# A change to a kernel

A Trainium2 kernel in raw Bass. Each change is traced through the code before it is run; then its result is given, and at the end why.

## The inputs

From the reference program:

~~~python
kernel_name = 'mk_adaln_attn_ffn_d1_seqx_r4_091a1c'
~~~

The reference program's inputs, by name, type and shape:

~~~text
x: float32 [32, 64, 1024]
itok_B_8_3872: int32 [32]
itok_B_0_15: int32 [32]
L0_cond_log_dt: float32 [64]
L0_cond_C: float32 [64, 64, 2]
L0_cond_log_A_real: float32 [64, 64]
L0_cond_A_imag: float32 [64, 64]
L0_cond_D: float32 [64]
L0_attn_Wq: float32 [1024, 1024]
L0_attn_Wk: float32 [256, 1024]
L0_attn_Wv: float32 [256, 1024]
L0_attn_Wo: float32 [1024, 1024]
L0_cond2_weights: float32 [16, 64, 64]
L0_ffn_W_base: float32 [1024, 1024]
L0_ffn_gate_W: float32 [8, 1024]
L0_ffn_A: float32 [8, 8, 1024]
L0_ffn_B: float32 [8, 1024, 8]
~~~

## The kernel

This version passes the check below. Parts that the changes do not touch are left out, as marked.

~~~python
from contextlib import ExitStack
import concourse.bass as bass
import numpy as np
from concourse import mybir
F32 = mybir.dt.float32
F32R = mybir.dt.float32r
I32 = mybir.dt.int32
U32 = mybir.dt.uint32
ALU = mybir.AluOpType
ACT = mybir.ActivationFunctionType
AX_X = mybir.AxisListType.X
P = 128
NB, S, L = 32, 64, 1024
TOK = NB * S
NJ = L // P
NMODE = 64
HD, NKV, REP = 32, 8, 4
NG = NKV // 4
NQT = NG * REP
NPAIR = NB // 2
NE, RANK = 8, 8
NPROJ = NE + NE * RANK
NBASE = NPROJ + L
JOINT = [(0, 256), (256, 676), (676, NBASE)]
NCOND = 16
SCALING = 2.0
HB = 32
HGRP = 8
NHG = S // HGRP
HALF = P // 2
GP = HGRP // 2
KROW = P - 1 + L
ROUND = 12582912.0
SIN_SCALE = 6.283184
TWO_PI = 2.0 * np.pi
def _short(v, bits):
    m, e = np.frexp(v)
    return float(np.ldexp(np.round(m * 2.0 ** bits), int(e) - bits))
PI_A = 6.28125
PI_B = _short(TWO_PI - PI_A, 11)
PI_C = float(TWO_PI - PI_A - PI_B)
CONSTS = {}
def _layout(*fields):
    at = 0
    for name, n in fields:
        CONSTS[name] = (at, n)
        at += n
    return at
NCONST = _layout(("ident", P), ("cos", S), ("sin", S), ("causal", S), ("pos", NJ), ("step", HB),
# ... lines 50 to 52 left out
    def put(name, v):
        at, n = CONSTS[name]
        t[:, at:at + n] = v
# ... lines 56 to 75 left out
def across(ap, n):
    return ap.unsqueeze(1).to_broadcast([ap.shape[0], n, ap.shape[1]])
def along(ap, n):
    return ap.unsqueeze(2).to_broadcast([ap.shape[0], ap.shape[1], n])
def build(nc, x_conv, x_nat, lens, cond, modes, d_skip,
          w_qk, w_v, w_o, w_cond, w_ffn, w_b, consts, out):
    ctx = ExitStack()
    with ctx:
        def sb(name, shape, dt=F32, stack=ctx):
            return stack.enter_context(nc.sbuf_tensor(name, shape, dt))
        def signal(name):
            return ctx.enter_context(nc.semaphore(name))
        def signals(name, ring):
            return [signal(f"{name}{i}") for i in range(ring)]
        kpad = nc.dram_tensor("kpad", [S, KROW + 1], F32, kind="Internal")
        k_dram = nc.dram_tensor("k_rows", [NG, P, TOK], F32, kind="Internal").ap()
        q_dram = nc.dram_tensor("q_rows", [NB, P, NQT, S], F32, kind="Internal").ap()
        v_dram = nc.dram_tensor("v_rows", [TOK, NKV * HD], F32, kind="Internal").ap()
        x1_dram = nc.dram_tensor("x1_scratch", [TOK, L], F32, kind="Internal").ap()
        ps = ctx.enter_context(nc.psum_tensor("ps", [P, 8, 512], F32))
        cst = sb("cst", [P, NCONST])
        def C(name):
            at, n = CONSTS[name]
            return cst[:, at:at + n]
        s12 = ExitStack()
        y = [sb(f"y_{n}", [P, NJ, NB, S], F32R, s12) for n in ("hi", "lo")]
        WR = 3
        W_FIRST = 6
# ... lines 104 to 106 left out
        TR = 3
        toep = sb("toep", [P, TR, L + HALF], F32, s1)
        XH, XR = 2, 2
# ... lines 110 to 118 left out
        GC = HGRP * HB
# ... lines 120 to 126 left out
        RR = 2
        rot = sb("rot", [P, RR, 512], F32, s2)
        rc = sb("rc", [P, RR, 512], F32, s2)
        SR = 3
# ... lines 131 to 133 left out
        VR = 4
        vc = sb("vc", [P, VR, 2, 2, 4 * HD], F32, s2)
        CR = 3
# ... lines 137 to 144 left out
        def fill(stack, name, upto):
            n = upto - sum(used.get(stack, []))
            take(stack, name, [P, n])
        def take(stack, name, shape, dt=F32):
            used.setdefault(stack, []).append(int(np.prod(shape[1:])))
            return sb(name, shape, dt, stack)
        Y_END = 2 * NJ * NB * S
        W_PART = WR * NJ * P
        ROPE_AT = Y_END + 3 * W_PART
        Q_AT = ROPE_AT + (2 * RR + SR) * 512
        QTOK = TOK // 4
        y_cols = [p[:].rearrange("p j b s -> p j (b s)") for p in y]
        def wo(part, t):
            return y_cols[part][:, 2 * (t % 4):2 * (t % 4) + 2, t // 4 * QTOK:(t // 4 + 1) * QTOK]
# ... lines 159 to 162 left out
        def wo_raw(t):
            return raw_cols[:, 2 * (t % 4):2 * (t % 4) + 2, t // 4 * QTOK:(t // 4 + 1) * QTOK]
        def ot(part, i):
            return y_cols[part][:, 2 * (i % 2):2 * (i % 2) + 2, 2 * QTOK:3 * QTOK]
        s3 = ExitStack()
        def spare(name, part, j, shape):
            fill(s3, f"before_{name}", (part * NJ + j) * 4 * QTOK + 2 * QTOK)
            return take(s3, name, shape)
# ... lines 171 to 182 left out
        WB_EARLY = 6
        wb_late = [take(s4, f"wb_{t}", [P, 2, NBASE], F32R) for t in range(WB_EARLY, NJ)]
        fill(s4, "rest_of_y_hi", Y_END // 2)
        NH = NE * RANK
# ... lines 187 to 196 left out
        WB_FREE = 4
# ... lines 198 to 238 left out
        pe_s, v_sc, v_max, g_sub, a_exp, v_sum, v_rec, g_prob = [signal(n) for n in (
            "pe_s", "v_sc", "v_max", "g_sub", "a_exp", "v_sum", "v_rec", "g_prob")]
        v_pt, pe_o, a_othi, v_otlo, pe_y, a_pr, g_x1 = [signal(n) for n in (
            "v_pt", "pe_o", "a_othi", "v_otlo", "pe_y", "a_pr", "g_x1")]
# ... lines 243 to 250 left out
        def bank(n):
            return ps[:, n, :]
        PASSES = ((0, 0), (0, 1), (1, 0))
        names64 = ("dt", "ar", "rho", "rho32", "th", "k", "r", "vr", "v32", "e1", "tanh", "sh", "ch",
                   "cm1", "nr", "ni", "den", "t0", "t1", "t2", "gr", "gi", "cr", "ci")
        def M(name):
            return t64[:, names64.index(name), :]
        LOGDT, LOGA, AIM, CRE, CIM = (prm[:, i, :] for i in range(5))
        def load_parameters(sp):
            for half in (slice(0, NMODE), slice(NMODE, P)):
                sp.dma_start(prm[half, :, :], modes).then_inc(ld_prm, 16)
            sp.dma_start(cst[:], consts).then_inc(ld_cst, 16)
            load_x_conv(sp, 0)
            sp.wait_ge(g_zero, 2)
            sp.dma_start(kpad.ap()[:, 0:P - 1], zeros).then_inc(st_zero, 16)
            skip = d_skip.rearrange("(a g u k) -> k a g u", a=1, u=2, k=GP)
            for k in range(GP):
                sp.dma_start(d_at[k * HB:k * HB + 1, :, :], skip[k], allow_slow_non_contiguous=True).then_inc(ld_d, 16)
            sp.dma_start(len_i[:], lens.partition_broadcast(P)).then_inc(ld_len, 16)
        def decay_rates(act):
            act.wait_ge(ld_prm, 16 * 2)
            act.activation(M("dt"), LOGDT, ACT.Exp).then_inc(a_set, 1)
            act.activation(M("ar"), LOGA, ACT.Exp).then_inc(a_set, 1)
            act.wait_ge(v_rho, 1)
            act.activation(M("e1"), M("rho"), ACT.Exp).then_inc(a_set, 1)
            act.activation(M("tanh"), M("rho"), ACT.Tanh, scale=0.5).then_inc(a_set, 1)
        def magnitudes(act, g):
            for i in range(2):
                act.wait_ge(g_mag, 2 * g + i + 1)
                act.activation(mg[:, i, :], mg[:, i, :], ACT.Exp).then_inc(a_mag, 1)
        def sines(act, g):
            act.wait_ge(v_round, 3 * (g + 1))
            for i in range(3):
                act.activation(rn[:, i, :], rn[:, i, :], ACT.Sin, scale=-SIN_SCALE,
                                          bias=C("off_rad")[:, i:i + 1]).then_inc(a_sin, 1)
        def first_magnitudes_and_sines(act):
            magnitudes(act, 0)
            act.wait_ge(v_ang, 1)
            act.wait_ge(ld_cst, 16)
            act.activation(M("sh"), M("r"), ACT.Sin, scale=0.5).then_inc(a_set, 1)
            act.activation(M("ch"), M("r"), ACT.Sin, scale=0.4999998, bias=C("half_pi")).then_inc(a_set, 1)
            sines(act, 0)
        def exponents(gp, g):
            if 2 * g > 0:
                gp.wait_ge(v_tab, 2 * g)
            hs = slice(g * HGRP, (g + 1) * HGRP)
            for i, r in enumerate(("rho32", "rho")):
                gp.tensor_tensor(mg[:, i, :].rearrange("p (h s) -> p h s", s=HB), along(M(r)[:, hs], HB),
                                            across(C("step"), HGRP), ALU.mult).then_inc(g_mag, 1)
        def first_exponents(gp):
            gp.memset(zeros, 0.0).then_inc(g_zero, 1)
            gp.memset(d_at[:], 0.0).then_inc(g_zero, 1)
            gp.wait_ge(ld_cst, 16)
            gp.wait_ge(v_rho, 1)
            exponents(gp, 0)
        def chain(v, ins):
            ins.then_inc(v_set, 1)
            chain.n += 1
            if chain.n > 0:
                v.wait_ge(v_set, chain.n)
        chain.n = 0
        def phase_rates(v):
            v.wait_ge(a_set, 2)
            chain(v, v.tensor_scalar(M("ar"), M("ar"), -1.0, None, ALU.mult))
            chain(v, v.tensor_tensor(M("rho"), M("ar"), M("dt"), ALU.mult))
            v.tensor_scalar(M("rho32"), M("rho"), float(HB), None, ALU.mult).then_inc(v_rho, 1)
            chain(v, v.tensor_tensor(M("th"), AIM, M("dt"), ALU.mult))
            chain(v, v.tensor_scalar(M("k"), M("th"), 1.0 / TWO_PI, ROUND, ALU.mult, ALU.add))
# ... lines 319 to 324 left out
            chain(v, v.tensor_scalar(M("t1"), M("t0"), ROUND, None, ALU.subtract))
            v.scalar_tensor_tensor(M("v32"), M("vr"), float(HB), M("t1"), ALU.mult, ALU.subtract).then_inc(v_ang, 1)
            v.wait_ge(v_ang, 1)
        def phases(v, g):
            hs = slice(g * HGRP, (g + 1) * HGRP)
            for i, r in enumerate(("v32", "vr")):
                v.tensor_tensor(ph[:, i, :].rearrange("p (h s) -> p h s", s=HB), along(M(r)[:, hs], HB),
                                          across(C("step"), HGRP), ALU.mult).then_inc(v_ph, 1)
            v.wait_ge(v_ph, 5 * g + 2)
            for i, part in enumerate((0, 0, 1)):
                v.tensor_scalar(rn[:, i, :], ph[:, part, :], C("off")[:, i:i + 1], ROUND, ALU.add, ALU.add).then_inc(v_ph, 1)
            v.wait_ge(v_ph, 5 * g + 5)
            for i, part in enumerate((0, 0, 1)):
                v.scalar_tensor_tensor(rn[:, i, :], rn[:, i, :], ROUND, ph[:, part, :],
                                                    ALU.subtract, ALU.subtract).then_inc(v_round, 1)
# ... lines 340 to 367 left out
        def tables(v, g):
            hs = slice(g * HGRP, (g + 1) * HGRP)
            v.wait_ge(a_sin, 3 * (g + 1))
            for i, c in enumerate(("cr", "ci")):
                w = rn[:, i, :].rearrange("p (h s) -> p h s", s=HB)
                chain(v, v.tensor_tensor(w, w, along(M(c)[:, hs], HB), ALU.mult))
            chain(v, v.tensor_tensor(rn[:, 0, :], rn[:, 0, :], rn[:, 1, :], ALU.subtract))
            v.wait_ge(a_mag, 2 * (g + 1))
            if g > 0:
                v.wait_ge(pe_k, g)
            v.tensor_tensor(ltab, rn[:, 0, :], mg[:, 0, :], ALU.mult).then_inc(v_tab, 1)
            v.tensor_tensor(rtab, rn[:, 2, :], mg[:, 1, :], ALU.mult).then_inc(v_tab, 1)
        def kernels_pe(pe, g):
            pe.wait_ge(v_tab, 2 * (g + 1))
            if g > 0:
                pe.wait_ge(v_ke, g)
            for u in range(2):
                cols = slice(u * P, (u + 1) * P)
                for r in range(2):
                    rows = slice(r * HALF, (r + 1) * HALF)
                    mm = pe.matmul(ps[:, 6 + r, cols], ltab[rows, cols], rtab[rows, cols], start=True, stop=True)
            mm.then_inc(pe_k, 1)
# ... lines 390 to 403 left out
        def store_kernels(sp, g):
            sp.wait_ge(v_k, g + 1)
            heads = kpad.ap()[g * HGRP:(g + 1) * HGRP, P - 1:P - 1 + L].rearrange("(u k) (a b) -> k a u b", u=2, b=HB)
            for k in range(GP):
                sp.dma_start(heads[k], ksb[k * HB:(k + 1) * HB, g % 2, :, k * HB:(k + 1) * HB]).then_inc(st_k[g % 2 * GP + k], 16)
        def head(n, r):
            return n // GP * HGRP + r * GP + n % GP
        def load_x_conv(sp, t):
            if t >= XR:
                sp.wait_ge(pe_conv, (t - XR + 1) * XH)
            halves = x_conv.rearrange("(c q) h n -> q c h n", c=2)
            for r in range(2):
                first = head(t * XH, r)
                sp.dma_start(xc[r * HALF:(r + 1) * HALF, t % XR, :, :, :], halves[:, :, first:first + XH, :]).then_inc(ld_xc[t % XR], 16)
        def load_toeplitz(sp, n):
            if n - TR + 1 > 0:
                sp.wait_ge(pe_conv, n - TR + 1)
            for r in range(2):
                sp.dma_start(toep[r * HALF:(r + 1) * HALF, n % TR, :],
                             bass.AP(kpad, head(n, r) * (KROW + 1) + 0, [[1, HALF], [1, L + HALF]])).then_inc(ld_toep[n % TR], 16)
        def conv_loads(sp):
# ... lines 425 to 428 left out
            for n in range(S // 2):
# ... lines 430 to 440 left out
                if n == W_FIRST + 8:
                    sp.dma_start(wraw[:, 2, :], w_qk[0]).then_inc(ld_w[2], 16)
        def wide(pe, n, c, d, start, stop=False, first=None, end=NJ):
            at = d * P + (1 - c) * HALF
            first = d if first is None else first
            for r in range(2):
                rows = slice(r * HALF, (r + 1) * HALF)
                mm = pe.matmul(ps[:, 2 * (n % 3) + r, first * NB:end * NB], toep[rows, n % TR, at:at + P],
                               xc[rows, n // XH % XR, 1 - c, n % XH, (first - d) * NB:(end - d) * NB],
                               start=start, stop=stop)
            return mm
        def narrow(pe, n, c, d, start, stop=False):
            for half in range(2):
                at = d * P + (1 + half - c) * HALF
                for r in range(2):
                    rows = slice(r * HALF, (r + 1) * HALF)
                    mm = pe.matmul(ps[half * HALF:(half + 1) * HALF, 2 * (n % 3) + r, d * NB:NJ * NB], toep[rows, n % TR, at:at + HALF],
                                   xc[rows, n // XH % XR, 1 - c, n % XH, 0:(NJ - d) * NB],
                                   start=start, stop=stop)
            return mm
# ... lines 461 to 484 left out
        def conv_matmuls(pe):
            kernels_pe(pe, 0)
            for n in range(S // 2):
                convolve(pe, n)
                if n == 0:
                    kernels_pe(pe, 1)
                if n % GP == 3 and n // GP + 2 < NHG:
                    kernels_pe(pe, n // GP + 2)
# ... lines 493 to 521 left out
        def y_pair(part, n, i):
            return y[part][:, :, :, head(n, i)]
        def ym_pair(n, i):
            return ym[:, n % 2, i, :].rearrange("p (j b) -> p j b", b=NB)
# ... lines 526 to 555 left out
        NU = NG + NQT
        def w_slot(m):
            return slice(0, 2) if m < 0 else slice((m + 2) % WR, (m + 2) % WR + 1)
        def w_loaded(eng, m):
            s = w_slot(m).start
            eng.wait_ge(ld_w[s], 16 * (2 if m < 0 else (m - 1) // WR + 3 if s == 0 else m // WR + 1))
        def w_users(m):
            return 0 if m <= 0 else 1 if m < WR else m - WR + 2
        def load_weights(sp, m):
            if w_users(m) > 0:
                sp.wait_ge(a_whi, w_users(m))
            if w_users(m) > 0:
                sp.wait_ge(g_wlo, w_users(m))
            s = w_slot(m).start
            sp.dma_start(wraw[:, s, :], w_qk[m]).then_inc(ld_w[s], 16)
        def weight_hi(act, m):
            w_loaded(act, m)
            if w_users(m) > 0:
                act.wait_ge(pe_unit, w_users(m))
            act.activation(wsp[0][:, w_slot(m), :], wraw[:, w_slot(m), :], ACT.Copy).then_inc(a_whi, 1)
        def value_weight_lo(gp, part):
            gp.wait_ge(a_whi, 1)
            return gp.tensor_tensor(wsp[1][:, part, :], wraw[:, part, :], wsp[0][:, part, :].bitcast(F32), ALU.subtract)
        def weight_lo(gp, m):
            gp.wait_ge(a_whi, m + 2)
            gp.tensor_tensor(wsp[1][:, w_slot(m), :], wraw[:, w_slot(m), :],
                                        wsp[0][:, w_slot(m), :].bitcast(F32), ALU.subtract).then_inc(g_wlo, 1)
        NVB = TOK // P // 2
        Z = NU - 1
        TAIL = 4 * (NU - 3)
        ORDER = [(m, g) for m in range(NU - 3) for g in range(4)] + [(m, g) for g in range(4) for m in range(NU - 3, NU)]
        N_Z = [ORDER.index((Z, g)) for g in range(4)]
        LEAD = N_Z[1]
        def next_weights(n):
            return {TAIL - 2: NU - 2, TAIL: NU - 1}.get(n, n // 4 + 1 if n % 4 == 0 and n < TAIL else None)
        def kq_bank(n):
            m, g = ORDER[n]
            return bank(4 * (m % 2) + g) if n < TAIL else bank(4 + (n - TAIL) % 4)
        def tile_done(eng, n):
            m, g = ORDER[n]
            if g < 3:
                eng.wait_ge(pe_m, sum(other < 3 for _, other in ORDER[:n + 1]))
            else:
                eng.wait_ge(pe_unit, m + 2)
        def stores_up_to(n):
            return 16 * sum(2 if k < NVB else 1 for k in range(n % SR, n + 1, SR))
        def stored(eng, n):
            eng.wait_ge(st_stg[n % SR], stores_up_to(n))
        def qkv_transfers(sp):
            load_weights(sp, 1)
            load_weights(sp, 2)
            for n in range(NVB):
                sp.wait_ge(a_v, n + 1)
                for t in range(2):
                    tok = slice((2 * n + t) * P, (2 * n + t + 1) * P)
                    sp.dma_start(v_dram[tok, :], rf[:, n % SR, t * 256:(t + 1) * 256]).then_inc(st_stg[n % SR], 16)
            for i, (m, g) in enumerate(ORDER):
# ... lines 613 to 620 left out
                if i == LEAD + 1:
                    tile_done(sp, LEAD)
                    for t in range(4, NQT):
                        load_w3(sp, t)
                if i == LEAD + 3:
# ... lines 626 to 649 left out
        def qkv_matmuls(pe):
# ... lines 651 to 658 left out
            for n in range(NVB):
                for t in range(2):
                    tok = slice((2 * n + t) * P, (2 * n + t + 1) * P)
                    for j in range(NJ):
                        for a, b in PASSES:
# ... lines 664 to 666 left out
            for n, (m, g) in enumerate(ORDER):
                if g == 0:
                    pe.wait_ge(a_whi, m + 2)
                    pe.wait_ge(g_wlo, m + 2)
                lead = n - LEAD
                if 0 <= lead < CR:
                    scores(pe, lead)
                if lead in (4, 6):
                    values(pe, (lead - 4) // 2)
                if lead == 5:
                    scores(pe, CR)
                w = [x[:, w_slot(m).start, :].rearrange("p (j d) -> p j d", j=NJ) for x in wsp]
                if m < 2:
                    pe.wait_ge(a_v, 4 * m + g + 1)
                elif n < TAIL:
                    pe.wait_ge(v_rcos, n - 7)
                else:
# ... lines 684 to 689 left out
        def v_ready(eng, n):
            if n < NVB - 1:
                eng.wait_ge(pe_v, n + 1)
            else:
                eng.wait_ge(pe_unit, 1)
        def staging_free(eng, n):
            if n >= SR:
                stored(eng, n - SR)
        def qkv_hi(act):
# ... lines 699 to 703 left out
            for n in range(4 * NU):
                if next_weights(n) is not None:
                    weight_hi(act, next_weights(n))
            for t in range(4):
                wo_hi(act, t)
            exponentials(act, 0)
            exponentials(act, 1)
            exponentials(act, 2)
            for t in range(4, NQT):
                wo_hi(act, t)
        def qkv_rope(v):
            swap = [(i + HD // 2) % HD for i in range(HD)]
            v.wait_ge(g_ylo, S // 2)
            v.tensor_copy(causal[:], across(C("causal"), REP)).then_inc(v_causal, 1)
            for n in range(4 * NU):
                m, g = ORDER[n]
                lead = n - LEAD
                if lead == 0:
                    v.wait_ge(v_causal, 1)
                if 0 <= lead < CR:
                    scale_and_max(v, lead)
                if lead in (1, 2):
                    sums(v, lead - 1)
                if lead == 3:
                    turn_probs(v, 0)
                if lead in (4, 6):
                    o_lo(v, (lead - 4) // 2)
                    turn_probs(v, (lead - 4) // 2 + 1)
                    sums(v, (lead - 4) // 2 + 2)
                if lead in (5, 6):
                    scale_and_max(v, lead - 2)
                for t in WO_LO_V.get(lead, ()):
                    wo_lo(v, t)
                tile_done(v, n)
                if n + 1 - RR > 0:
                    v.wait_ge(g_rsum, n + 1 - RR)
                acc = kq_bank(n)
                v.stream_shuffle(rot[:, n % RR, :], acc, swap).then_inc(v_rot, 1)
                v.tensor_tensor(rc[:, n % RR, :].rearrange("p (b s) -> p b s", s=S),
                                            acc.rearrange("p (b s) -> p b s", s=S), across(C("cos"), 8), ALU.mult).then_inc(v_rcos, 1)
        def qkv_rope_sin(gp):
            for n in range(4 * NU):
                if next_weights(n) is not None:
                    weight_lo(gp, next_weights(n))
                lead = n - LEAD
                if 0 <= lead < CR:
                    subtract_max(gp, lead)
                if 1 <= lead <= CR:
                    normalise(gp, lead - 1)
                if lead == 5:
                    subtract_max(gp, CR)
                if lead == 6:
                    normalise(gp, CR)
                for t in WO_LO_G.get(lead, ()):
                    wo_lo(gp, t)
                gp.wait_ge(v_rot, n + 1)
                r = rot[:, n % RR, :].rearrange("p (b s) -> p b s", s=S)
                gp.tensor_tensor(r, r, across(C("sin"), 8), ALU.mult).then_inc(g_rsin, 1)
                gp.wait_ge(g_rsin, n + 1)
                gp.wait_ge(v_rcos, n + 1)
                staging_free(gp, NVB + n)
                gp.tensor_tensor(rf[:, (NVB + n) % SR, :], rot[:, n % RR, :], rc[:, n % RR, :], ALU.add).then_inc(g_rsum, 1)
        NUNIT = 2 * NPAIR
        FIRST = 2
        STEPS = range(FIRST, NUNIT + 2)
        INV_SQRT = 1.0 / float(np.sqrt(HD))
        W4_TILES = {22: (0,), 24: (1,), 26: (2,), 28: (3,), NUNIT: (4,), NUNIT + 1: (5,)}
        WO_GP = (3, 5, 7)
        WO_LO_V = {2: (0,), 3: (1, 2), 5: (4,), 6: (6,)}
        WO_LO_G = {3: (3,), 4: (5,), 6: (7,)}
        def wo_split(eng, t):
            eng.wait_ge(a_w3, t + 1)
            if sum(n not in WO_GP for n in range(t + 1)) > 0:
                eng.wait_ge(v_w3, sum(n not in WO_GP for n in range(t + 1)))
            if sum(n in WO_GP for n in range(t + 1)) > 0:
                eng.wait_ge(g_w3, sum(n in WO_GP for n in range(t + 1)))
        def wo_hi(act, t):
            act.wait_ge(ld_w3[t], 16)
            act.activation(wo(0, t), wo_raw(t), ACT.Copy).then_inc(a_w3, 1)
        def wo_lo(eng, t):
            eng.wait_ge(a_w3, t + 1)
            ins = eng.tensor_tensor(wo(1, t), wo_raw(t), wo(0, t).bitcast(F32), ALU.subtract)
            ins.then_inc(g_w3 if t in WO_GP else v_w3, 1)
        def load_kv(sp, i):
            if i >= 2:
                sp.wait_ge(pe_s, 2 * (i - 2) + 2)
            if i >= VR:
                sp.wait_ge(pe_o, 2 * (i - VR) + 2)
            sp.dma_start(kc[:, i % 2, :, :], k_dram[:, :, i * P:(i + 1) * P].rearrange("t p k -> p t k")).then_inc(ld_k[i % 2], 16)
            rows = v_dram[i * P:(i + 1) * P, :].rearrange("(b j k) c -> k (b j) c", b=2, j=2)
            for quad in range(4):
                G = quad // 2
                sp.dma_start(vc[quad * HB:(quad + 1) * HB, i % VR, :, :, :].rearrange("p b j c -> p (b j) c"),
                             rows[:, :, G * 4 * HD:(G + 1) * 4 * HD]).then_inc(ld_v[i % VR], 16)
        def load_q(sp, i):
            if i >= 2:
                sp.wait_ge(pe_s, 2 * (i - 2) + 2)
            sp.dma_start(q_sb[i % 2][:], q_dram[2 * i:2 * i + 2].rearrange("b p t s -> p b t s")).then_inc(ld_q[i % 2], 16)
        def load_w3(sp, t):
            sp.dma_start(wo_raw(t), w_o[:, t, :].rearrange("p (n c) -> p n c", n=2)).then_inc(ld_w3[t], 16)
        def store_x1(sp, i):
            sp.wait_ge(g_x1, 2 * i + 2)
            sp.dma_start(x1_dram[i * P:(i + 1) * P, :], xr[i % 3][:]).then_inc(st_x1[i % 3], 16)
        def load_residual(sp, i):
            if i >= 3:
                sp.wait_ge(st_x1[(i - 3) % 3], 16 * ((i - 3) // 3 + 1))
            sp.dma_start(xr[i % 3][:], x_nat[i * P:(i + 1) * P, :]).then_inc(ld_x[i % 3], 16)
        def attention_transfers(sp):
            for i in range(NPAIR):
# ... lines 813 to 820 left out
                if i >= 1:
                    store_x1(sp, i - 1)
                    if i + 1 < NPAIR:
                        load_residual(sp, i + 1)
            sp.wait_ge(pe_o, NUNIT)
            for t in range(WB_FREE, WB_EARLY):
                load_w4(sp, t)
            store_x1(sp, NPAIR - 1)
        def scores(pe, u):
            i, b = u // 2, u % 2
            pe.wait_ge(ld_q[i % 2], 16 * (i // 2 + 1))
            pe.wait_ge(ld_k[i % 2], 16 * (i // 2 + 1))
            if u == 0:
                pe.wait_ge(v_rcos, TAIL)
            else:
                pe.wait_ge(v_sc, u)
            if u >= CR:
                pe.wait_ge(a_othi, u - CR + 1)
                pe.wait_ge(v_otlo, u - CR + 1)
            for rep in range(REP):
                for G in range(NG):
                    for g in range(4):
                        rows = slice(g * HD, (g + 1) * HD)
                        mm = pe.matmul(ps[G * S:(G + 1) * S, g, rep * S:(rep + 1) * S], q_sb[i % 2][rows, b, G * REP + rep, :],
                                       kc[rows, i % 2, G, b * S:(b + 1) * S], start=True, stop=True)
            mm.then_inc(pe_s, 1)
        def values(pe, u):
            i, b = u // 2, u % 2
            pe.wait_ge(ld_v[i % VR], 16 * 4 * (i // VR + 1))
            pe.wait_ge(v_pt, u + 1)
            pe.wait_ge(v_sc, min(u + CR, NUNIT))
            if u > 0:
                pe.wait_ge(a_othi, u)
                pe.wait_ge(v_otlo, u)
            probs = pt[:].rearrange("p (g r j q) -> p g r j q", g=4, r=REP, j=2)
            for j in range(2):
                for quad in range(4):
                    G, late = quad // 2, quad % 2
                    if j > late:
                        continue
                    rows = slice(quad * HB, (quad + 1) * HB)
                    for g in range(4):
                        mm = pe.matmul(ps[g * HD:(g + 1) * HD, quad, 256:384], vc[rows, i % VR, b, j, g * HD:(g + 1) * HD],
                                       probs[rows, g, :, j, :], start=(j == 0), stop=(j == late))
            mm.then_inc(pe_o, 1)
        def o_banks(G):
            return ps[:, 2 * G:2 * G + 2, 256:384].rearrange("p h (r q) -> p h r q", q=HB)
        def o_heads(part, u, G):
            b = u % 2
            return ot(part, u // 2)[:, G, :].rearrange("p (r h q) -> p h r q", r=REP, h=4)[:, 2 * b:2 * b + 2, :, :]
        def o_hi(act, u):
            act.wait_ge(pe_o, u + 1)
            if u >= 4:
                act.wait_ge(pe_y, 2 * (u // 2 - 1))
            act.activation(o_heads(0, u, 0), o_banks(0), ACT.Copy)
            act.activation(o_heads(0, u, 1), o_banks(1), ACT.Copy).then_inc(a_othi, 1)
        def o_lo(v, u):
            v.wait_ge(a_othi, u + 1)
            v.tensor_tensor(o_heads(1, u, 0), o_banks(0), o_heads(0, u, 0).bitcast(F32), ALU.subtract)
            v.tensor_tensor(o_heads(1, u, 1), o_banks(1), o_heads(0, u, 1).bitcast(F32), ALU.subtract).then_inc(v_otlo, 1)
        STOPS = (0, 8, 18, 24)
        def project(pe, i, n, piece):
            if piece == 0:
                if n == 0:
                    pe.wait_ge(a_othi, 2 * i + 2)
                    pe.wait_ge(v_otlo, 2 * i + 2)
                if i == 0:
                    pe.wait_ge(v_rcos, 4 * NU - 1 + n)
                else:
                    pe.wait_ge(a_pr, 2 * (i - 1) + n + 1)
            for at in range(STOPS[piece], STOPS[piece + 1]):
                t, (a, c) = at // 3, PASSES[at % 3]
                if i + n == 0 and at % 3 == 0:
                    wo_split(pe, t)
                heads = ot(a, i)[:, t // REP, t % REP * P:(t % REP + 1) * P]
                mm = pe.matmul(ps[:, 6 + n, :], heads, wo(c, t)[:, n, :],
                               start=(at == 0), stop=(at == 3 * NQT - 1))
            if piece == 2:
                mm.then_inc(pe_y, 1)
        def attention_matmuls(pe):
            scores(pe, CR + 1)
            for w in STEPS:
                i, n = w // 2 - 1, w % 2
                project(pe, i, n, 0)
                if w < NUNIT:
                    values(pe, w)
                if w == NUNIT + 1:
                    mix_channels(pe, 0)
                project(pe, i, n, 1)
                if w + CR < NUNIT:
                    scores(pe, w + CR)
                project(pe, i, n, 2)
        def sc_groups(u):
            return sc[:, u % CR, :].rearrange("p (g k) -> p g k", k=S)
        def scale_and_max(v, u):
            v.wait_ge(pe_s, u + 1)
            v.scalar_tensor_tensor(sc[:, u % CR, :].rearrange("p (g k) -> p g k", g=4), ps[:, 0:4, 0:256], INV_SQRT,
                                   across(causal[:].rearrange("p r k -> p (r k)"), 4), ALU.mult, ALU.add).then_inc(v_sc, 1)
            v.wait_ge(v_sc, u + 1)
            v.tensor_reduce(stat[:, u % CR, 0, :], sc_groups(u), AX_X, ALU.max).then_inc(v_max, 1)
        def subtract_max(gp, u):
            gp.wait_ge(v_max, u + 1)
            gp.tensor_tensor(sc_groups(u), sc_groups(u), along(stat[:, u % CR, 0, :], S), ALU.subtract).then_inc(g_sub, 1)
        def exponentials(act, u):
            act.wait_ge(g_sub, u + 1)
            act.activation(sc[:, u % CR, :], sc[:, u % CR, :], ACT.Exp).then_inc(a_exp, 1)
        def sums(v, u):
            v.wait_ge(a_exp, u + 1)
            v.tensor_reduce(stat[:, u % CR, 1, :], sc_groups(u), AX_X, ALU.add).then_inc(v_sum, 1)
            v.wait_ge(v_sum, u + 1)
            v.reciprocal(stat[:, u % CR, 2, :], stat[:, u % CR, 1, :]).then_inc(v_rec, 1)
        def normalise(gp, u):
            gp.wait_ge(v_rec, u + 1)
            gp.tensor_tensor(sc_groups(u), sc_groups(u), along(stat[:, u % CR, 2, :], S), ALU.mult).then_inc(g_prob, 1)
        def turn_probs(v, u):
            v.wait_ge(g_prob, u + 1)
            if u > 0:
                v.wait_ge(pe_o, u)
            v.transpose(pt[:], sc[:, u % CR, :]).then_inc(v_pt, 1)
        def attention_softmax(v):
            for w in STEPS:
                if w == 4:
                    v.wait_ge(ld_cond, 16)
                    for b in range(2):
                        r = slice(b * S, (b + 1) * S)
                        v.tensor_scalar(cidx[r, :], cidx_i[r, b::2], float(S), C("chan")[r, :],
                                                    ALU.mult, ALU.add).then_inc(v_cidx, 1)
                if w < NUNIT:
                    o_lo(v, w)
                if w + 1 < NUNIT:
                    turn_probs(v, w + 1)
                if w + 2 < NUNIT:
                    sums(v, w + 2)
                if w + CR < NUNIT:
                    scale_and_max(v, w + CR)
                for t in W4_TILES.get(w, ()):
                    w4_lo(v, t)
                if w == NUNIT + 1:
                    xf_lo(v, 0)
        def add_residual(gp, i, n):
            gp.wait_ge(a_pr, 2 * i + n + 1)
            gp.wait_ge(ld_x[i % 3], 16 * (i // 3 + 1))
            x = xr[i % 3][:, n * 512:(n + 1) * 512]
            gp.tensor_tensor(x, pr[:, n, :], x, ALU.add).then_inc(g_x1, 1)
        def attention_scale(gp):
            for w in range(FIRST, NUNIT + 3):
                u = w + 2
                if u < NUNIT:
                    subtract_max(gp, u)
                if w >= 3:
                    add_residual(gp, (w - 1) // 2 - 1, (w - 1) % 2)
                if u < NUNIT:
                    normalise(gp, u)
                if u == 6:
                    for half in range(2):
                        gp.memset(mix[half][:], 0.0).then_inc(g_zero3, 1)
                if 8 <= u < 8 + NPAIR:
                    gp.wait_ge(v_cidx, 2)
                    i = u - 8
# ... lines 980 to 982 left out
        def take_projection(act, i, n):
            act.wait_ge(pe_y, 2 * i + n + 1)
            if i > 0:
                act.wait_ge(g_x1, 2 * (i - 1) + n + 1)
            act.activation(pr[:, n, :], bank(6 + n), ACT.Copy).then_inc(a_pr, 1)
        def attention_hi(act):
            o_hi(act, 0)
            o_hi(act, 1)
            exponentials(act, CR)
            for w in STEPS:
                if w > FIRST:
                    take_projection(act, (w - 1) // 2 - 1, (w - 1) % 2)
                if w < NUNIT:
                    o_hi(act, w)
                if w + 2 < NUNIT:
                    exponentials(act, w + 2)
                for t in W4_TILES.get(w, ()):
                    w4_hi(act, t)
                if w == 8 + NPAIR:
                    act.wait_ge(ld_cmix, 16 * NPAIR)
                    act.wait_ge(g_zero3, 2)
                    for b in range(2):
                        r = slice(b * S, (b + 1) * S)
                        for half in range(2):
                            act.activation(mix[half][r, :, b * S:(b + 1) * S], craw[r, half * 8:half * 8 + 8, :],
                                           ACT.Copy).then_inc(a_mix, 1)
                if w == NUNIT:
                    xf_hi(act, 0)
            take_projection(act, NPAIR - 1, 1)
        def load_x1(sp, i):
            if i >= 4:
                sp.wait_ge(st_out[(i - 4) % 4], 16 * ((i - 4) // 4 + 1))
            if i >= NPAIR - 3:
                sp.wait_ge(st_x1[i % 3], 16 * (i // 3 + 1))
            sp.dma_start(x1[i % 4][:], x1_dram[i * P:(i + 1) * P, :]).then_inc(ld_x1[i % 4], 16)
        def load_w4(sp, t):
            sp.dma_start(wb_raw[t][:, 1, :], w_ffn[:, t, :]).then_inc(ld_w4[t], 16)
        def ffn_transfers(sp):
# ... lines 1021 to 1026 left out
            for i in range(NPAIR + 1):
                if i + 2 < NPAIR:
                    load_x1(sp, i + 2)
                if 1 <= i < NPAIR:
                    if 3 * i > 0:
                        sp.wait_ge(v_out, 3 * i)
                    sp.dma_start(out[(i - 1) * P:i * P, :], x1[(i - 1) % 4][:]).then_inc(st_out[(i - 1) % 4], 16)
            for piece, (lo, hi) in enumerate(JOINT):
                sp.wait_ge(v_out, 3 * (NPAIR - 1) + piece + 1)
                cols = slice(max(lo - NPROJ, 0), hi - NPROJ)
                sp.dma_start(out[(NPAIR - 1) * P:, cols], x1[(NPAIR - 1) % 4][:, cols]).then_inc(st_last, 16)
            for i in range(NPAIR - 4, NPAIR - 1):
                sp.wait_ge(st_out[i % 4], 16 * (i // 4 + 1))
            sp.wait_ge(st_last, 16 * 3)
        def mix_channels(pe, i):
            pe.wait_ge(ld_x1[i % 4], 16 * (i // 4 + 1))
            pe.wait_ge(a_mix, 4)
            if i == 0:
                pe.wait_ge(v_sc, NUNIT)
                pe.wait_ge(a_othi, NUNIT)
                pe.wait_ge(v_otlo, NUNIT)
            for half in range(2):
                if 2 * (i - 1) + half + 1 > 0:
                    pe.wait_ge(v_xflo, 2 * (i - 1) + half + 1)
                if half == 1:
                    if i - 1 > 0:
                        pe.wait_ge(a_hthi, i - 1)
                    if i - 1 > 0:
                        pe.wait_ge(v_htlo, i - 1)
                for t in range(4):
                    at = (half * 4 + t) * P
                    mm = pe.matmul(ps[:, half, t * P:(t + 1) * P], x1[i % 4][:, at:at + P], mix[i // 8][:, i % 8, :],
                                   start=True, stop=True)
                mm.then_inc(pe_mix, 1)
        def joint_bank(i, piece):
            return ps[:, 2 + 3 * (i % 2) + piece, :]
        def own_experts(i):
            lo, hi = JOINT[0]
            return joint_bank(i, 0)[:, hi:hi + hi - NPROJ]
        def joint(pe, i, half):
# ... lines 1067 to 1078 left out
            for t, pieces in order:
                pe.wait_ge(a_w4, t + 1)
                pe.wait_ge(v_w4, t + 1)
                for a, c in PASSES:
                    for piece in pieces:
                        lo, hi = JOINT[piece]
                        mm = pe.matmul(joint_bank(i, piece)[:, 0:hi - lo], xf[i % 2][:, a, t, :], wb[t][:, c, lo:hi],
# ... lines 1086 to 1089 left out
        def turn_h(pe, i):
            pe.wait_ge(v_h, i + 1)
            pe.wait_ge(v_xflo, min(2 * (i + 2), 2 * NPAIR))
            if i > 0:
                pe.wait_ge(v_htlo, i)
            pe.transpose(turned_h, hw[:].rearrange("p a n -> p (a n)"), C("ident")).then_inc(pe_ht, 1)
        def experts(pe, i):
            pe.wait_ge(a_hthi, i + 1)
            pe.wait_ge(v_htlo, i + 1)
            for piece, (lo, hi) in enumerate(JOINT):
                col = slice(max(lo - NPROJ, 0), hi - NPROJ)
                dst = joint_bank(i, piece)[:, 0:hi - lo] if piece else own_experts(i)
                pe.matmul(dst, ht[:], bexp_hi[:, col], start=(piece == 0), stop=False)
                mm = pe.matmul(dst, ht[:], bexp_lo[:, col], start=False, stop=True)
                mm.then_inc(pe_out, 1)
# ... lines 1105 to 1118 left out
        def xf_hi(act, i):
            if i - 1 > 0:
                act.wait_ge(pe_f, i - 1)
            for half in range(2):
                act.wait_ge(pe_mix, 2 * i + half + 1)
                act.activation(xf[i % 2][:, 0, half * 4:half * 4 + 4, :],
                                           bank(half).rearrange("p (t q) -> p t q", q=P), ACT.Copy).then_inc(a_xfhi, 1)
        def w4_hi(act, t):
            act.wait_ge(ld_w4[t], 16)
            act.activation(wb[t][:, 0, :], wb_raw[t][:, 1, :], ACT.Copy).then_inc(a_w4, 1)
        def w4_lo(v, t):
            v.wait_ge(a_w4, t + 1)
            v.tensor_tensor(wb[t][:, 1, :], wb_raw[t][:, 1, :], wb[t][:, 0, :].bitcast(F32),
                            ALU.subtract).then_inc(v_w4, 1)
# ... lines 1133 to 1150 left out
        def ffn_expert_lo(gp):
            gp.wait_ge(a_p4, 1)
            gp.tensor_tensor(bexp_lo[:], bexp_raw[:], bexp_hi[:].bitcast(F32), ALU.subtract).then_inc(g_p4, 1)
        GATE_STEPS = 11
        def gate(v, i):
            n0 = GATE_STEPS * i
            def link(k, ins):
                ins.then_inc(v_gate, 1)
                v.wait_ge(v_gate, n0 + k)
# ... lines 1160 to 1188 left out
        def xf_lo(v, i):
            for half in range(2):
                v.wait_ge(a_xfhi, 2 * i + half + 1)
                dst, hi = (xf[i % 2][:, part, half * 4:half * 4 + 4, :] for part in (1, 0))
                v.tensor_tensor(dst, bank(half).rearrange("p (t q) -> p t q", q=P), hi.bitcast(F32),
                                            ALU.subtract).then_inc(v_xflo, 1)
        def ffn_gates(v):
            for t in range(WB_EARLY, NJ):
                w4_lo(v, t)
            for i in range(NPAIR + 1):
# ... lines 1199 to 1204 left out
                if i >= 1:
                    v.wait_ge(v_base, i)
                    for piece, (lo, hi) in enumerate(JOINT):
                        v.wait_ge(pe_out, 3 * (i - 1) + piece + 1)
                        x = x1[(i - 1) % 4][:, max(lo - NPROJ, 0):hi - NPROJ]
                        total = joint_bank(i - 1, piece)[:, 0:hi - lo] if piece else own_experts(i - 1)
# ... lines 1211 to 1213 left out
        def _(sp):
            load_parameters(sp)
            conv_loads(sp)
            qkv_transfers(sp)
            attention_transfers(sp)
            ffn_transfers(sp)
        @block.gpsimd
        def _(gp):
            first_exponents(gp)
            conv_lo(gp)
            qkv_rope_sin(gp)
            attention_scale(gp)
            ffn_expert_lo(gp)
        @block.scalar
        def _(act):
            decay_rates(act)
            first_magnitudes_and_sines(act)
            conv_hi(act)
            qkv_hi(act)
            attention_hi(act)
            ffn_hi(act)
        @block.vector
        def _(v):
            phase_rates(v)
            first_tables(v)
            conv_masks(v)
            qkv_rope(v)
            attention_softmax(v)
            ffn_gates(v)
        @block.tensor
        def _(pe):
            conv_matmuls(pe)
            qkv_matmuls(pe)
            attention_matmuls(pe)
            ffn_matmuls(pe)
def _layouts(i):
    def head_rows(w, heads):
        return w.reshape(-1, HD, L)[heads].reshape(-1, L)
    def feature_major(w):
        return w.reshape(-1, NJ, P).transpose(2, 1, 0)
# ... lines 1254 to 1273 left out
def kernel(**inputs):
# ... lines 1275 to 1278 left out
    for n, a in enumerate(_layouts({k: np.asarray(v) for k, v in inputs.items()})):
        a = np.ascontiguousarray(a)
        arrays[f"in_{n}_dram"] = a
        args.append(nc.dram_tensor(f"in_{n}_dram", a.shape, mybir.dt.from_np(a.dtype), kind="ExternalInput").ap())
    out = nc.dram_tensor("out_dram", (TOK, L), F32, kind="ExternalOutput").ap()
# ... lines 1284 to 1287 left out
~~~

## The check

Each version is built for the chip and then run in the instruction-level simulator with its race detector on. The run must end, and the outputs must be finite and agree with the reference within bounds. A version can fail by a data race, a semaphore race, a deadlock, NaN or inf, wrong values, a read of memory that it has not written, or a refusal by the build. The simulator fills memory that was never written with NaN and refuses most reads of bytes that still belong to an earlier tile. The race detector takes semaphore waits and drains, with what follows from them, as order. Queue order serves between TensorE's matmuls and transposes, except in the row-tile case below; on another engine it does not order a compute instruction's write after an earlier compute instruction's read, whatever the distance. It also counts as data races, when nothing orders them, two engines on one PSUM bank and 32-partition quadrant, reads included; two matmuls from different row tiles of one tiling mode into one bank and quadrant; and two Pool instructions in which different Q7 cores both read or both write the same 16 partitions, the cores being counted from each operand's start partition. A wait on an engine's compute instruction covers its earlier compute instructions. Most reads of SBUF or PSUM bytes last written under another tensor's name are refused, padding included.

## Change 1, to the kernel above

~~~diff
--- before.py
+++ after.py
@@ -672,9 +672,7 @@
                 if 0 <= lead < CR:
                     scores(pe, lead)
                 if lead in (4, 6):
-                    values(pe, (lead - 4) // 2)
-                if lead == 5:
-                    scores(pe, CR)
+                    values_and_scores(pe, (lead - 4) // 2)
                 w = [x[:, w_slot(m).start, :].rearrange("p (j d) -> p j d", j=NJ) for x in wsp]
                 if m < 2:
                     pe.wait_ge(a_v, 4 * m + g + 1)
@@ -707,10 +705,15 @@
             for t in range(4):
                 wo_hi(act, t)
             exponentials(act, 0)
+            wo_hi(act, 4)
+            wo_hi(act, 5)
             exponentials(act, 1)
+            wo_hi(act, 6)
+            o_hi(act, 0)
             exponentials(act, 2)
-            for t in range(4, NQT):
-                wo_hi(act, t)
+            o_hi(act, 1)
+            wo_hi(act, 7)
+            exponentials(act, 3)
         def qkv_rope(v):
             swap = [(i + HD // 2) % HD for i in range(HD)]
             v.wait_ge(g_ylo, S // 2)
@@ -720,20 +723,34 @@
                 lead = n - LEAD
                 if lead == 0:
                     v.wait_ge(v_causal, 1)
-                if 0 <= lead < CR:
-                    scale_and_max(v, lead)
-                if lead in (1, 2):
-                    sums(v, lead - 1)
+                    scale(v, 0)
+                    maximum(v, 0)
+                    wo_lo(v, 0)
+                if lead == 1:
+                    scale(v, 1)
+                    sums(v, 0)
+                    maximum(v, 1)
+                    wo_lo(v, 1)
+                if lead == 2:
+                    scale(v, 2)
                 if lead == 3:
                     turn_probs(v, 0)
-                if lead in (4, 6):
-                    o_lo(v, (lead - 4) // 2)
-                    turn_probs(v, (lead - 4) // 2 + 1)
-                    sums(v, (lead - 4) // 2 + 2)
-                if lead in (5, 6):
-                    scale_and_max(v, lead - 2)
-                for t in WO_LO_V.get(lead, ()):
-                    wo_lo(v, t)
+                    maximum(v, 2)
+                    wo_lo(v, 2)
+                if lead == 4:
+                    sums(v, 1)
+                    scale(v, 3)
+                    maximum(v, 3)
+                    o_lo(v, 0)
+                    sums(v, 2)
+                    wo_lo(v, 4)
+                    turn_probs(v, 1)
+                if lead == 6:
+                    turn_probs(v, 2)
+                    scale(v, 4)
+                    o_lo(v, 1)
+                    sums(v, 3)
+                    maximum(v, 4)
                 tile_done(v, n)
                 if n + 1 - RR > 0:
                     v.wait_ge(g_rsum, n + 1 - RR)
@@ -741,21 +758,27 @@
                 v.stream_shuffle(rot[:, n % RR, :], acc, swap).then_inc(v_rot, 1)
                 v.tensor_tensor(rc[:, n % RR, :].rearrange("p (b s) -> p b s", s=S),
                                             acc.rearrange("p (b s) -> p b s", s=S), across(C("cos"), 8), ALU.mult).then_inc(v_rcos, 1)
+            wo_lo(v, 6)
         def qkv_rope_sin(gp):
             for n in range(4 * NU):
                 if next_weights(n) is not None:
                     weight_lo(gp, next_weights(n))
                 lead = n - LEAD
-                if 0 <= lead < CR:
-                    subtract_max(gp, lead)
-                if 1 <= lead <= CR:
-                    normalise(gp, lead - 1)
+                if lead == 0:
+                    subtract_max(gp, 0)
+                    wo_lo(gp, 3)
+                if lead == 1:
+                    normalise(gp, 0)
+                    subtract_max(gp, 1)
+                if lead == 3:
+                    wo_lo(gp, 5)
+                    subtract_max(gp, 2)
+                if lead == 4:
+                    normalise(gp, 1)
+                    normalise(gp, 2)
+                    subtract_max(gp, 3)
                 if lead == 5:
-                    subtract_max(gp, CR)
-                if lead == 6:
-                    normalise(gp, CR)
-                for t in WO_LO_G.get(lead, ()):
-                    wo_lo(gp, t)
+                    wo_lo(gp, 7)
                 gp.wait_ge(v_rot, n + 1)
                 r = rot[:, n % RR, :].rearrange("p (b s) -> p b s", s=S)
                 gp.tensor_tensor(r, r, across(C("sin"), 8), ALU.mult).then_inc(g_rsin, 1)
@@ -769,8 +792,6 @@
         INV_SQRT = 1.0 / float(np.sqrt(HD))
         W4_TILES = {22: (0,), 24: (1,), 26: (2,), 28: (3,), NUNIT: (4,), NUNIT + 1: (5,)}
         WO_GP = (3, 5, 7)
-        WO_LO_V = {2: (0,), 3: (1, 2), 5: (4,), 6: (6,)}
-        WO_LO_G = {3: (3,), 4: (5,), 6: (7,)}
         def wo_split(eng, t):
             eng.wait_ge(a_w3, t + 1)
             if sum(n not in WO_GP for n in range(t + 1)) > 0:
@@ -834,9 +855,6 @@
                 pe.wait_ge(v_rcos, TAIL)
             else:
                 pe.wait_ge(v_sc, u)
-            if u >= CR:
-                pe.wait_ge(a_othi, u - CR + 1)
-                pe.wait_ge(v_otlo, u - CR + 1)
             for rep in range(REP):
                 for G in range(NG):
                     for g in range(4):
@@ -854,15 +872,19 @@
                 pe.wait_ge(v_otlo, u)
             probs = pt[:].rearrange("p (g r j q) -> p g r j q", g=4, r=REP, j=2)
             for j in range(2):
-                for quad in range(4):
-                    G, late = quad // 2, quad % 2
-                    if j > late:
-                        continue
-                    rows = slice(quad * HB, (quad + 1) * HB)
-                    for g in range(4):
+                for g in range(4):
+                    for quad in range(4):
+                        G, late = quad // 2, quad % 2
+                        if j > late:
+                            continue
+                        rows = slice(quad * HB, (quad + 1) * HB)
                         mm = pe.matmul(ps[g * HD:(g + 1) * HD, quad, 256:384], vc[rows, i % VR, b, j, g * HD:(g + 1) * HD],
                                        probs[rows, g, :, j, :], start=(j == 0), stop=(j == late))
             mm.then_inc(pe_o, 1)
+        def values_and_scores(pe, u):
+            values(pe, u)
+            if u + CR < NUNIT:
+                scores(pe, u + CR)
         def o_banks(G):
             return ps[:, 2 * G:2 * G + 2, 256:384].rearrange("p h (r q) -> p h r q", q=HB)
         def o_heads(part, u, G):
@@ -870,6 +892,7 @@
             return ot(part, u // 2)[:, G, :].rearrange("p (r h q) -> p h r q", r=REP, h=4)[:, 2 * b:2 * b + 2, :, :]
         def o_hi(act, u):
             act.wait_ge(pe_o, u + 1)
+            act.wait_ge(pe_s, min(u + CR + 1, NUNIT))
             if u >= 4:
                 act.wait_ge(pe_y, 2 * (u // 2 - 1))
             act.activation(o_heads(0, u, 0), o_banks(0), ACT.Copy)
@@ -878,9 +901,8 @@
             v.wait_ge(a_othi, u + 1)
             v.tensor_tensor(o_heads(1, u, 0), o_banks(0), o_heads(0, u, 0).bitcast(F32), ALU.subtract)
             v.tensor_tensor(o_heads(1, u, 1), o_banks(1), o_heads(0, u, 1).bitcast(F32), ALU.subtract).then_inc(v_otlo, 1)
-        STOPS = (0, 8, 18, 24)
-        def project(pe, i, n, piece):
-            if piece == 0:
+        def project(pe, i, n, first=0, end=3 * NQT):
+            if first == 0:
                 if n == 0:
                     pe.wait_ge(a_othi, 2 * i + 2)
                     pe.wait_ge(v_otlo, 2 * i + 2)
@@ -888,34 +910,32 @@
                     pe.wait_ge(v_rcos, 4 * NU - 1 + n)
                 else:
                     pe.wait_ge(a_pr, 2 * (i - 1) + n + 1)
-            for at in range(STOPS[piece], STOPS[piece + 1]):
+            for at in range(first, end):
                 t, (a, c) = at // 3, PASSES[at % 3]
                 if i + n == 0 and at % 3 == 0:
                     wo_split(pe, t)
                 heads = ot(a, i)[:, t // REP, t % REP * P:(t % REP + 1) * P]
                 mm = pe.matmul(ps[:, 6 + n, :], heads, wo(c, t)[:, n, :],
                                start=(at == 0), stop=(at == 3 * NQT - 1))
-            if piece == 2:
+            if end == 3 * NQT:
                 mm.then_inc(pe_y, 1)
         def attention_matmuls(pe):
-            scores(pe, CR + 1)
             for w in STEPS:
                 i, n = w // 2 - 1, w % 2
-                project(pe, i, n, 0)
                 if w < NUNIT:
-                    values(pe, w)
-                if w == NUNIT + 1:
-                    mix_channels(pe, 0)
-                project(pe, i, n, 1)
-                if w + CR < NUNIT:
-                    scores(pe, w + CR)
-                project(pe, i, n, 2)
+                    values_and_scores(pe, w)
+                if w < NUNIT + 1:
+                    project(pe, i, n)
+            project(pe, NPAIR - 1, 1, end=NQT)
+            mix_channels(pe, 0)
+            project(pe, NPAIR - 1, 1, first=NQT)
         def sc_groups(u):
             return sc[:, u % CR, :].rearrange("p (g k) -> p g k", k=S)
-        def scale_and_max(v, u):
+        def scale(v, u):
             v.wait_ge(pe_s, u + 1)
             v.scalar_tensor_tensor(sc[:, u % CR, :].rearrange("p (g k) -> p g k", g=4), ps[:, 0:4, 0:256], INV_SQRT,
                                    across(causal[:].rearrange("p r k -> p (r k)"), 4), ALU.mult, ALU.add).then_inc(v_sc, 1)
+        def maximum(v, u):
             v.wait_ge(v_sc, u + 1)
             v.tensor_reduce(stat[:, u % CR, 0, :], sc_groups(u), AX_X, ALU.max).then_inc(v_max, 1)
         def subtract_max(gp, u):
@@ -945,14 +965,16 @@
                         r = slice(b * S, (b + 1) * S)
                         v.tensor_scalar(cidx[r, :], cidx_i[r, b::2], float(S), C("chan")[r, :],
                                                     ALU.mult, ALU.add).then_inc(v_cidx, 1)
+                if w + CR < NUNIT:
+                    scale(v, w + CR)
                 if w < NUNIT:
                     o_lo(v, w)
+                if w + CR < NUNIT:
+                    maximum(v, w + CR)
                 if w + 1 < NUNIT:
                     turn_probs(v, w + 1)
                 if w + 2 < NUNIT:
                     sums(v, w + 2)
-                if w + CR < NUNIT:
-                    scale_and_max(v, w + CR)
                 for t in W4_TILES.get(w, ()):
                     w4_lo(v, t)
                 if w == NUNIT + 1:
@@ -967,10 +989,10 @@
                 u = w + 2
                 if u < NUNIT:
                     subtract_max(gp, u)
+                if w + 1 < NUNIT:
+                    normalise(gp, w + 1)
                 if w >= 3:
                     add_residual(gp, (w - 1) // 2 - 1, (w - 1) % 2)
-                if u < NUNIT:
-                    normalise(gp, u)
                 if u == 6:
                     for half in range(2):
                         gp.memset(mix[half][:], 0.0).then_inc(g_zero3, 1)
@@ -986,9 +1008,6 @@
                 act.wait_ge(g_x1, 2 * (i - 1) + n + 1)
             act.activation(pr[:, n, :], bank(6 + n), ACT.Copy).then_inc(a_pr, 1)
         def attention_hi(act):
-            o_hi(act, 0)
-            o_hi(act, 1)
-            exponentials(act, CR)
             for w in STEPS:
                 if w > FIRST:
                     take_projection(act, (w - 1) // 2 - 1, (w - 1) % 2)
~~~

### Trace

1. Hunks in order.
- qkv_matmuls: `values(u)` and `scores(u+CR)` become `values_and_scores` at lead 4 and 6; `scores(3)` moves from lead 5 to 4, `scores(4)` to lead 6. Banks 0-3; pe_s, pe_o.
- qkv_hi: wo_hi 4-7, o_hi 0-1, exponentials 0-3 interleaved; a_w3, a_othi, a_exp.
- qkv_rope: scale, maximum, sums, turn_probs, o_lo, wo_lo reordered; `wo_lo(v, 6)` after the loop.
- qkv_rope_sin: subtract_max 0-3, normalise 0-2, wo_lo 3, 5, 7; normalise(3) leaves.
- WO_LO tables removed.
- scores: waits on a_othi and v_otlo removed.
- values: g loop outside, quad loop inside.
- o_hi: new wait on pe_s.
- project: first/end replace pieces; attention_matmuls reordered.
- scale_and_max split; attention_softmax order scale, o_lo, maximum, turn_probs, sums.
- attention_scale: `normalise(w + 1)` before add_residual.
- attention_hi: head moved to qkv_hi.

2. Constants. NG=2, NQT=8, NU=10, TAIL=28, CR=3, NUNIT=32. ORDER from 28 runs (7,0),(8,0),(9,0),(7,1),(8,1),(9,1), so LEAD=33 and lead 0..6 is n=33..39. Tail tiles use banks 4-7. Parts of qkv_matmuls, qkv_hi, qkv_transfers and attention_transfers are left out.

3. Counts. Each semaphore is raised in unit order: scale 0-4 then w+3=5..31; maximum likewise; sums 0-3 then 4..31; turn_probs 0-2 then 3..31; normalise 0-2 then w+1=3..31; subtract_max and exponentials 0-3 then 4..31; o_hi and o_lo 0, 1 then 2..31; scores 0-4 then 5..31. wo_lo on VectorE is 0,1,2,4,6 and on GpSimd 3,5,7, matching `wo_split`. No unit is doubled or dropped.

4. Does `scores(u+3)` write banks 0-3 while ACT or DVE reads them? `values(u)` precedes it and waits `v_sc >= min(u+3,32)`, `a_othi >= u`, `v_otlo >= u`, so scale(u+2), o_hi(u-1), o_lo(u-1) are done. o_hi(u) waits `pe_s >= u+4`, that is scores(u+3). o_lo(u) waits a_othi u+1. TensorE is kept apart from both readers. For the row tiles, scores maps row tile g to bank g and values maps row tile quad to bank quad, so each bank keeps one row tile in either loop order. Accumulation in values: each (quad, g) owns its own bank and quadrant, j=0 starts and j=1 follows before any scores start; the bits are intact.

5. Do ACT and DVE meet each other on banks 0-3? ScalarE:
`act.wait_ge(pe_o, u + 1)`, `act.wait_ge(pe_s, min(u + CR + 1, NUNIT))`, then Copy from `o_banks(0)` = `ps[:, 0:2, 256:384]` and `o_banks(1)` = `ps[:, 2:4, 256:384]`, all 128 partitions.
VectorE: `scale(v, u+3)` waits `pe_s >= u+4`, then reads `ps[:, 0:4, 0:256]`, all 128 partitions.
For u=0: o_hi(0) needs pe_o 1, pe_s 4; scale(3) at lead 4 needs pe_s 4. The same increment, from scores(3), releases both.
Is scale(3) ordered after o_hi(0)? VectorE's latest waits on ScalarE and GpSimd before scale(3) at lead 4 are a_exp 2 (`sums(v, 1)`), a_w3 3, g_prob 1 and rope waits on g_rsum. ACT's order is exp0, wo4, wo5, exp1, wo6, o_hi0, so a_exp 2 covers only exp1. GpSimd's lead-3 wait is a_w3 6 (wo5), also earlier than o_hi0. pe_s 4 carries values(0), which has no a_othi wait at u=0. The first wait on a_othi 1 is in `o_lo(v, 0)`, which follows scale(3).
Is o_hi(0) ordered after scale(3)? ACT's earlier waits are g_sub 2 (v_max 2, so scale(1)) and ld_w3; pe_s 4 carries v_sc 3, so scale(2). scale(3) raises v_sc to 4, which nothing before o_hi(0) awaits.
The passing code had scores(3) wait a_othi 1 and v_otlo 1, so scale(3) followed o_hi(0) through pe_s. Those waits are the removed ones.
Middle trip w=10: o_hi(10) and scale(13) both wait pe_s 14. ACT's earlier waits give g_sub 12 through exponentials(11), so scale(11), and v_sc 13 through PE, so scale(12). VectorE's last ACT waits are a_othi 10 and a_exp 12, both before o_hi(10). Unordered again, and likewise up to w=28 with scale(31).
The Trainium skill, page "PSUM — Partial Sum Buffer", states that two engines on one bank and quadrant collide even when both read and the columns are disjoint, and the check counts this as a data race. The pair is unordered on every schedule.

6. Does a deadlock come before that pair? Lead 0: scale0 needs scores0; maximum0, sub0, exp0 follow; wo_lo(v,0) needs a_w3 1; GpSimd wo_lo 3 needs a_w3 4, both raised before exp0. Lead 1: sums0 needs exp0; norm0 needs v_rec 1; sub1 needs maximum1. exp1 stands behind wo4 and wo5, which need `ld_w3[4]`, `ld_w3[5]`; SP loads these at i = LEAD+1 after `tile_done(sp, LEAD)`, tile 33, which TensorE issues right after scores0. Lead 3: turn_probs0 needs norm0; GpSimd wo_lo 5 needs wo5. Lead 4: values0 needs v_pt 1 and v_sc 3, both raised by lead 3; scores3 needs v_sc 3 and `ld_q[1]`, `ld_k[1]` at 16, as scores2 did. sums1 needs exp1, available. No cycle is visible before pe_s reaches 4.

7. Later leads. Lead 4 VectorE: o_lo0 needs o_hi0 (after wo6, ld_w3[6]); sums2 needs exp2, which needs sub2 from GpSimd lead 3; turn_probs1 needs norm1 at GpSimd lead 4, after rope(36), whose v_rot and v_rcos 37 come from VectorE lead 3. Lead 6: values1 needs v_pt 2, v_sc 4, v_otlo 1; turn_probs2 needs pe_o 2 and norm2; scores4 needs pair 2's q and k, loaded in lines left out. sums3 needs exp3, behind o_hi1 (pe_s 5). wo_lo(gp, 7) at lead 5 needs wo7, behind o_hi1, which needs scores4 at TensorE lead 6, after tile 38. Tile 38's wait is left out. VectorE rope(38) needs g_rsum 37 (GpSimd lead 3), and rope(39) needs g_rsum 38 (lead 4); neither sits behind the blocked lead 5. No cycle in the printed lines, and anything here comes after step 5's pair.

8. The sc and stat rings, slot u%3. scale(3) overwrites slot 0 after turn_probs0 read it on the same engine; pe_s 4 carries values0's wait v_pt 1, which orders it. In steady state scores(w+3) follows values(w), which waits v_pt w+1, so the slot is free, and normalise(w) lies behind that too. maximum(w+3) waits v_sc w+4 before writing stat.

9. Tail. `mix_channels(pe, 0)` keeps its waits v_sc 32, a_othi 32, v_otlo 32; project(15,1) is split at at=8 and accumulates in bank 7 while mix writes banks 0-1, with pe_y raised only at end=24. Apart from the waits on a_othi and v_otlo of step 5, removing `scores(pe, CR + 1)` drops no wait beyond those scores4 keeps. No buffer, operand type or space changes, so a build refusal is not indicated.

10. Forecast. The ScalarE read in o_hi(0) and the VectorE read in scale(3) share banks 0-3 on all quadrants with no order between them, first at lead 4 and then each step to w=28. It is certain on every schedule and precedes the unseen loads for scores4, the only possible hang. The run is expected to fail with a data race, a PSUM bank conflict.

Verdict before the run: it fails with a data race (chance of passing: 5 in 100).

### Result

The version failed with a data race.

~~~text
PsumBankConflict: PSUM bank conflict (core 0): DVE READ(ps) and the earlier Activation READ(ps) both use PSUM bank 0, partitions 0-31, and nothing orders them: the earlier instruction is Activation instruction #139 and engine DVE is only synchronized with Activation instructions through #137.
Prior Instruction I-1640 : ACT Activation wait:S[pe_s]>=4 out=[dt.float32r@y_hi_set+1024:[[16384, 128], [32, 2], [128, 4], [1, 32]]] in=[dt.float32@ps_set+256:[[4096, 128], [512, 2], [1, 128]], 0, 1, 0] func=ActivationFunctionType.Copy 
Current Instruction I-2741 : DVE TensorScalarPtr wait:S[pe_s]>=4 out=[dt.float32@sc_set:[[3072, 128], [1, 1024]]] in=[dt.float32@ps_set:[[4096, 128], [512, 4], [1, 256]], 0.17677669529663687, dt.float32@causal_set:[[256, 128], [0, 4], [1, 256]]] op0=AluOpType.mult reverse0=False op1=AluOpType.add reverse1=False apply_transpose=False is_tensor_scalar_addr=False is_scalar_tensor_tensor=True is_tensor_tensor_scan=False negate_second_output=False  update:S[v_sc]++1
~~~

## Trying a fix

Step 5 found this: Activation #139 is `o_hi(0)`, the DVE read `scale(v, 3)`, both released by `pe_s` 4. An order is missing. Making `o_hi(u)` wait for `scale(u+3)` through `v_sc` suits VectorE, where scale already precedes `o_lo(u)`, and leaves scores unheld.

~~~diff
--- before.py
+++ after.py
@@ -893,5 +893,5 @@
         def o_hi(act, u):
             act.wait_ge(pe_o, u + 1)
-            act.wait_ge(pe_s, min(u + CR + 1, NUNIT))
+            act.wait_ge(v_sc, min(u + CR + 1, NUNIT))
             if u >= 4:
                 act.wait_ge(pe_y, 2 * (u // 2 - 1))
~~~

`v_sc` u+4 follows scale(u+3), which itself waited `pe_s` u+4, so TensorE stays ordered too, and every u is covered. The new risk is a cycle: scale(3) needs only exponentials before `o_hi(0)`, and scale(4) needs `turn_probs(v, 2)`, whose exponentials(2) precedes `o_hi(1)`. No cycle shows. The loads for scores(4) rest on left-out lines, so a hidden hang remains possible. Chance of passing: 85 in 100.

The patched version passed the check.

The pass confirms that the `v_sc` wait orders every such pair and that no hang followed, the loads behind `scores(4)` included, which the try guessed at; the patched version was not run on a chip. The patch cures the fault; `o_hi(u)` can no longer overlap `scale(u+3)` or the VectorE work before it. "scale(3) needs only exponentials" is false: `wo_lo(v, 2)` before it also waits `a_w3 >= 3`, harmlessly, since `wo_hi(act, 2)` precedes `o_hi(0)`.

## Why change 1 failed

The rule is in the Trainium skill, page "PSUM — Partial Sum Buffer": two engines may not use one bank and quadrant at once, even both reading disjoint columns. Before the change, `scores(u)` waited `a_othi` and `v_otlo` at `u - CR + 1`, so the VectorE read came after the copy through `pe_s`.

A chip would be harmed whenever the reads overlap: that page reports `PSUM_COLLISION`, status 1004 and mostly wrong read data (not run on a chip).

The trace in hindsight. The forecast was right, and step 5 decided it. Steps 6, 7 and 10 rested on left-out lines, among them the q, k and v loads behind `scores(0)` to `scores(4)` and `values(0)` and `values(1)`, and the TensorE waits of the tail tiles; step 10's "the only possible hang" passes over those tile waits. The first result settles that no hang or refusal came before the conflict; the patched version's pass shows no later hang there either. The repeats up to w=28 are the same fault, not reported by the run.

To carry over. When waits on a PSUM reader's semaphore are removed from a matmul, or two readers come to wait on the same TensorE semaphore value, check that ScalarE and VectorE accesses to one bank and quadrant are still ordered against each other, even two reads at disjoint columns.
